# A change to a kernel

A Trainium2 kernel in raw Bass. Each change is traced through the code before it is run; then its result is given, and at the end why.

## The inputs

From the reference program:

~~~python
kernel_name = 'mk_adj_preln_d1_adj_r2_fe6a57'
_drawn_inputs = setup_inputs
def setup_inputs(seed: int=0):
    np.random.seed(seed)
    _w = jnp.asarray
    def _rec_inputs():
        import jax
        import jax.numpy as jnp
        _gk = jax.random.key(seed)
        x = -1.003e-05 + 0.01 * jax.random.normal(jax.random.fold_in(_gk, 1), (8192, 128), jnp.float32)
        _w = (1.0 + jnp.arange(8192, dtype=jnp.float32)) ** (-0.5)
        _w = _w / _w.mean()
        _pij = jnp.clip(0.00195312 * _w[:, None] * _w[None, :], 0.0, 1.0)
        _a = jax.random.uniform(jax.random.fold_in(_gk, 2), (8192, 8192)) < _pij
        adj = _a.astype(jnp.int32)
        return (x, adj)
    x, adj = _rec_inputs()
    def _L0_gnn_setup():
        import jax, jax.numpy as jnp
        import numpy as np
        EPS = 1e-07
        MAX_NORM = 1.0 - 0.001
        ALPHA = 0.2
        NEG_INF = -9000000000000000.0
        def _proj(x, max_norm=MAX_NORM):
            norm = jnp.clip(jnp.linalg.norm(x, axis=-1, keepdims=True), EPS)
            return jnp.where(norm > max_norm, x / norm * max_norm, x)
        def _logmap0(x):
            norm = jnp.clip(jnp.linalg.norm(x, axis=-1, keepdims=True), EPS, 1.0 - EPS)
            return jnp.arctanh(norm) * x / norm
        def _expmap0(v):
            norm = jnp.clip(jnp.linalg.norm(v, axis=-1, keepdims=True), EPS)
            return jnp.tanh(norm) * v / norm
        key = jax.random.key(seed)
        k1, k2, k3 = jax.random.split(key, 3)
        N, D = (6144, 128)
        x = jax.random.normal(k1, (N, D), dtype=jnp.float32) * 0.01
        adj = jax.random.randint(k2, (N, N), 0, 2, dtype=jnp.int32)
        a = jax.random.normal(k3, (2 * D, 1), dtype=jnp.float32) * 0.2
        a = _proj(a, 0.9)
        return {'x': x, 'adj': adj, 'a': a}
    _L0_gnn_all = _L0_gnn_setup()
    _L0_gnn_in = {k: v for k, v in _L0_gnn_all.items() if k in ('a',)}
    del _L0_gnn_all
    return {'x': x, 'adj': adj, 'L0_gnn_a': _L0_gnn_in['a']}
def setup_inputs(seed=0):
    import zlib
    import numpy as np
    out = dict(_drawn_inputs(seed))
    spreads = {}
    factors = {}
    for name, (base, spread) in spreads.items():
        noise = np.random.default_rng([zlib.crc32(name.encode()), seed]).standard_normal(out[name].shape)
        drawn = base * np.exp(spread * noise) if base else spread * noise
        out[name] = jnp.asarray(drawn.astype(out[name].dtype))
    for name, factor in factors.items():
        out[name] = (out[name] * factor).astype(out[name].dtype)
    return out
~~~

## The kernel

This version passes the check below.

~~~python
from contextlib import ExitStack
import concourse.bass as bass
from concourse import mybir
from concourse.bass import ds
ALU = mybir.AluOpType
ACT = mybir.ActivationFunctionType
AX_X = mybir.AxisListType.X
F32 = mybir.dt.float32
BF16 = mybir.dt.bfloat16
I32 = mybir.dt.int32
RMAX = bass.bass_isa.ReduceOp.max
P = 128
def gat_kernel(nc: bass.Bass, x: bass.AP, adj: bass.AP, att: bass.AP, out: bass.AP,
               a8_dram: bass.AP, brow_dram: bass.AP):
    N, D = x.shape
    NT = N // P
    R = 4
    BLK = R * P
    NB = N // BLK
    QW = 2048
    NQ = N // QW
    SQ = QW // P
    ST = N // P
    ORDER = [NQ - 1] + list(range(NQ - 1))
    DV = D + 1
    SLOPE = 0.2
    UP = 1.0 - SLOPE
    LN_EPS = 1e-5
    EPS = 1e-7
    NMAX = 1.0 - 2.0 ** -23
    MAX_NORM = 1.0 - 0.001
    BSC = 2.0 ** -24
    MARGIN = 60.0
    CH = 16
    NCH = NT // CH
    LEAD = 4
    SIGN_AT = [0, 3, 7, 10, 13, 17, 21, 25, 29, 33, 37, 41, 45, 47, 49, 51]
    MAX_AT = [j + 3 for j in SIGN_AT]
    STATS_AT = 55
    SAVE_AT, SQUARE_AT, TANH_AT = 4, 14, 40
    DEN_AT, SEED_AT, NORM_AT, GAIN_AT = 7, 20, 34, 46
    CONSTANTS = (0.5, 1.5)
    C_HALF, C_3HALF = range(2)
    ROOT_MAGIC = 0x5F3759DF
    TINY = 1e-30
    assert NB * BLK == N and D == P and ST % 4 == 0 and len(SIGN_AT) == NQ * R and NB % 2 == 0
    with ExitStack() as ctx:
        def sb(name, shape, dt=F32):
            return ctx.enter_context(nc.sbuf_tensor(name, shape, dt))
        def psum(name, shape, dt=F32):
            return ctx.enter_context(nc.psum_tensor(name, shape, dt))
        def sem(name):
            return ctx.enter_context(nc.semaphore(name))
        adj_sb = sb("adj_sb", [P, R, QW], I32)
        s_sb = sb("s_sb", [P, (NQ + 1) * R * QW], BF16)
        v = sb("v", [P, NT, DV])
        brow = sb("brow", [P, N], BF16)
        junk = sb("junk", [P, QW], BF16)
        a8row = sb("a8row", [P, 2 * BLK])
        t_sb = sb("t_sb", [P, 4, BLK])
        p_sb = sb("p_sb", [P, 4, BLK])
        diag = sb("diag", [P, 2 * BLK], BF16)
        fdiag = sb("fdiag", [P, BLK])
        musum = sb("musum", [P, DV])
        ident = sb("ident", [P, P])
        identb = sb("identb", [P, P], BF16)
        ones = sb("ones", [P, P])
        half = sb("half", [P, 2])
        avec = sb("avec", [P, 2])
        bns = sb("bns", [P, NT, 6])
        st = sb("st", [P, 16, NT])
        a8 = sb("a8", [P, NT])
        nb8 = sb("nb8", [P, NT])
        bias = sb("bias", [P, NT])
        mx = sb("mx", [P, 4])
        mxg = sb("mxg", [P, 4])
        glob = sb("glob", [P, 6])
        tr_a = sb("tr_a", [NT, P])
        tr_b = sb("tr_b", [NT, P], BF16)
        pm = sb("pm", [P, R, NQ])
        rs = sb("rs", [P, 6, R])
        acc_sb = sb("acc_sb", [P, R, DV])
        xb = sb("xb", [P, R, D])
        ob = sb("ob", [P, R, D])
        vb = sb("vb", [P, R, D])
        fs = sb("fs", [P, 12, R])
        sq = sb("sq", [P, R, D])
        con = sb("con", [P, 2, R])
        aoff = st[:, 5, :]
        h_t = s_sb[:, 0:2 * N].bitcast(F32)
        h_sq = adj_sb[:, 0, 0:CH * D].bitcast(F32)
        mb = [psum(f"mb{i}", [P, 512]) for i in range(4)]
        acc = psum("acc", [P, 4 * 512])
        ab_ps = acc[:, 0:2 * NT].rearrange("p (t k) -> p t k", k=2)
        mu_ps = acc[:, 512:512 + DV]
        tr_ps = acc[:, 1024:1024 + 2 * P]
        x_in = [sem(f"x_in{i}") for i in range(NCH)]
        a_in = sem("a_in")
        adj_in = [sem(f"adj_in{r}") for r in range(R)]
        consts = sem("consts")
        v_ones = sem("v_ones")
        stats_ok = sem("stats_ok")
        rstd_ok = sem("rstd_ok")
        sqrt_ok = sem("sqrt_ok")
        h_ok = sem("h_ok")
        norm_ok = sem("norm_ok")
        ht_ps = sem("ht_ps")
        ht_sb = sem("ht_sb")
        ab_ok = sem("ab_ok")
        log_in = sem("log_in")
        log_ok = sem("log_ok")
        fac_ok = sem("fac_ok")
        v_ok = sem("v_ok")
        mu_ok = sem("mu_ok")
        mx_ok = sem("mx_ok")
        mxg_ok = sem("mxg_ok")
        rows_in = sem("rows_in")
        rows_ps = sem("rows_ps")
        rows_sb = sem("rows_sb")
        rows_out = sem("rows_out")
        brow_in = sem("brow_in")
        a8_in = sem("a8_in")
        dve_c = sem("dve_c")
        pool_c = sem("pool_c")
        signs = sem("signs")
        rowmax = sem("rowmax")
        diag_ok = sem("diag_ok")
        fdiag_ok = sem("fdiag_ok")
        flag_used = sem("flag_used")
        d_ok = sem("d_ok")
        masked = sem("masked")
        t_ok = sem("t_ok")
        exp_ok = sem("exp_ok")
        pv_ok = sem("pv_ok")
        acc_out = sem("acc_out")
        rden_ok = sem("rden_ok")
        vb_ok = sem("vb_ok")
        ss_ok = sem("ss_ok")
        seed_ok = sem("seed_ok")
        root_ok = sem("root_ok")
        inv_ok = sem("inv_ok")
        gain_ok = sem("gain_ok")
        tanh_in = sem("tanh_in")
        tanh_ok = sem("tanh_ok")
        xb_in = sem("xb_in")
        ob_ok = sem("ob_ok")
        out_ok = sem("out_ok")
        x_view = x.rearrange("(t p) d -> p t d", p=P)
        block = ctx.enter_context(nc.Block())
        def signs_of(q, r, parity):
            c = (q + (parity if q == NQ - 1 else 0)) * (R * QW) + r * QW
            return s_sb[:, c:c + QW]
        def vd(t):
            return v[:, t, 0:D]
        @block.sync
        def _(sp):
            for c in range(NCH):
                sp.dma_start(v[:, c * CH:(c + 1) * CH, 0:D],
                             x_view[:, c * CH:(c + 1) * CH, :]).then_inc(x_in[c], 16)
            for k in range(2):
                sp.dma_start(avec[:, k:k + 1], att[k * P:(k + 1) * P, :]).then_inc(a_in, 16)
            def load_item(b, k, r, wait):
                if wait is not None:
                    sp.wait_ge(signs, wait)
                q = (k + NQ - 1) % NQ
                sp.dma_start(adj_sb[:, r, :], adj[ds(b * BLK + r * P, P), ds(q * QW, QW)]
                             ).then_inc(adj_in[r], 16)
            sp.wait_ge(norm_ok, 1)
            for r in range(R):
                load_item(0, 0, r, None)
            sp.wait_ge(rows_sb, 2)
            sp.dma_start(a8_dram.rearrange("(t p) -> t p", p=P), tr_a[:, :]).then_inc(rows_out, 16)
            sp.dma_start(brow_dram.rearrange("(t p) -> t p", p=P), tr_b[:, :]).then_inc(rows_out, 16)
            sp.wait_ge(rows_out, 32)
            sp.dma_start(brow[:, :], brow_dram.partition_broadcast(P)).then_inc(brow_in, 16)
            sp.dma_start(a8row[:, 0:BLK], a8_dram[0:BLK].partition_broadcast(P)).then_inc(a8_in, 16)
            for q in range(1, NQ):
                for r in range(R):
                    load_item(0, q, r, R * q + r - R + 1)
            def items(b):
                with sp.Fori(0, NQ) as k:
                    for r in range(R):
                        load_item(b, k, r, k * R + b * (R * NQ) + (r - R + 1))
                if not (isinstance(b, int) and b == 1):
                    sp.wait_ge(t_ok, (b - 1) * ST)
                sp.dma_start(a8row[:, ds(b % 2 * BLK, BLK)],
                             a8_dram[ds(b * BLK, BLK)].partition_broadcast(P)).then_inc(a8_in, 16)
            def rows(t, b):
                return t[ds(b * BLK, BLK), :].rearrange("(r p) d -> p r d", p=P)
            def load_x(b):
                sp.dma_start(xb[:, :, :], rows(x, b)).then_inc(xb_in, 16)
            def store(b):
                sp.wait_ge(ob_ok, b + 1)
                sp.dma_start(rows(out, b), ob[:, :, :]).then_inc(out_ok, 16)
            items(1)
            load_x(0)
            items(2)
            with sp.Fori(3, NB) as b:
                store(b - 3)
                load_x(b - 2)
                items(b)
            for b in range(NB - 3, NB):
                store(b)
                if b + 1 < NB:
                    load_x(b + 1)
            sp.wait_ge(out_ok, 16 * NB)
        @block.gpsimd
        def _(pool):
            nc.gpsimd.memset(ident[:, :], 0.0).then_inc(pool_c, 1)
            nc.gpsimd.memset(ones[:, :], 1.0)
            nc.gpsimd.memset(half[:, 0:1], 0.5)
            nc.gpsimd.memset(half[:, 1:2], -0.5)
            pool.wait_ge(pool_c, 1)
            nc.gpsimd.affine_select(out=ident[:, :], in_=ident[:, :], compare_op=ALU.not_equal, fill=1.0,
                                    base=0, pattern=[[-1, P]], channel_multiplier=1).then_inc(pool_c, 1)
            pool.wait_ge(pool_c, 2)
            nc.gpsimd.tensor_copy(identb[:, :], ident[:, :]).then_inc(consts, 1)
            nc.gpsimd.memset(v[:, :, D:DV], 1.0).then_inc(v_ones, 1)
            for c, value in enumerate(CONSTANTS):
                last = nc.gpsimd.memset(con[:, c, :], value)
            last.then_inc(pool_c, 1)
            pool.wait_ge(mx_ok, 1)
            nc.gpsimd.partition_all_reduce(mxg[:, 0:3], mx[:, 0:3], P, RMAX).then_inc(mxg_ok, 1)
            pool.wait_ge(pool_c, 3)
            G = nc.gpsimd
            dyn = {"base": 3}
            def chain(ins, n):
                ins.then_inc(pool_c, 1)
                pool.wait_ge(pool_c, dyn["base"] + n)
            def over_rows(small):
                return small.unsqueeze(2).broadcast_to([P, R, D])
            def over_tiles(square):
                return square.unsqueeze(1).broadcast_to([P, R, P])
            def diagonals(b, nth):
                pool.wait_ge(d_ok, nth)
                if not (isinstance(nth, int) and nth == 1):
                    pool.wait_ge(flag_used, b)
                half_of = diag[:, ds(b % 2 * BLK, BLK)].rearrange("p (r c) -> p r c", c=P)
                G.tensor_tensor(half_of, over_tiles(identb[:, :]), over_rows(rs[:, 4, :]), ALU.mult
                                ).then_inc(diag_ok, 1)
                G.tensor_tensor(fdiag[:, :].rearrange("p (r c) -> p r c", c=P), over_tiles(ident[:, :]),
                                over_rows(rs[:, 3, :]), ALU.mult).then_inc(fdiag_ok, 1)
            def weighted(done):
                pool.wait_ge(rden_ok, done)
                G.tensor_tensor(vb[:, :, :], acc_sb[:, :, 0:D], over_rows(fs[:, 0, :]), ALU.mult
                                ).then_inc(vb_ok, 1)
            def root(done):
                y, w = fs[:, 4, :], fs[:, 3, :]
                pool.wait_ge(seed_ok, done)
                chain(G.tensor_tensor(fs[:, 1, :], fs[:, 2, :], con[:, C_HALF, :], ALU.mult), 1)
                for k in range(3):
                    chain(G.tensor_tensor(w, y, y, ALU.mult), 4 * k + 2)
                    chain(G.tensor_tensor(w, w, fs[:, 1, :], ALU.mult), 4 * k + 3)
                    chain(G.tensor_tensor(w, con[:, C_3HALF, :], w, ALU.subtract), 4 * k + 4)
                    chain(G.tensor_tensor(y, y, w, ALU.mult), 4 * k + 5)
                G.tensor_tensor(fs[:, 5, :], fs[:, 2, :], y, ALU.mult).then_inc(root_ok, 1)
            ROOT_L, FIN_L = 13, 1
            def finish(done, n0):
                pool.wait_ge(gain_ok, done)
                if not (isinstance(done, int) and done == 1):
                    pool.wait_ge(out_ok, 16 * (done - 1))
                chain(G.tensor_tensor(ob[:, :, :], vb[:, :, :], over_rows(fs[:, 10, :]), ALU.mult), n0 + 1)
                pool.wait_ge(xb_in, 16 * done)
                G.tensor_tensor(ob[:, :, :], ob[:, :, :], xb[:, :, :], ALU.add).then_inc(ob_ok, 1)
            def output(done):
                weighted(done)
                root(done)
                finish(done, ROOT_L)
            diagonals(0, 1)
            diagonals(1, 2)
            output(1)
            diagonals(2, 3)
            base, per = 3 + ROOT_L + FIN_L, ROOT_L + FIN_L
            with pool.Fori(2, NB - 1) as done:
                dyn["base"] = (done - 2) * per + base
                output(done)
                diagonals(done + 1, done + 2)
            for done in (NB - 1, NB):
                dyn["base"] = 3 + (done - 1) * per
                output(done)
        @block.scalar
        def _(act):
            act.wait_ge(stats_ok, 1)
            nc.scalar.activation(st[:, 4, :], st[:, 3, :], ACT.Sqrt).then_inc(sqrt_ok, 1)
            act.wait_ge(rstd_ok, 1)
            for t in range(NT):
                nc.scalar.activation(vd(t), vd(t), ACT.Relu, bias=st[:, 6, t:t + 1],
                                     scale=st[:, 5, t:t + 1]).then_inc(h_ok, 1)
            for g in range(NT // 4):
                act.wait_ge(ht_ps, g + 1)
                nc.scalar.activation(h_t[:, g * 512:(g + 1) * 512], mb[g % 4][:, :], ACT.Copy
                                     ).then_inc(ht_sb, 1)
            act.wait_ge(norm_ok, 1)
            nc.scalar.activation(st[:, 8, :], st[:, 7, :], ACT.Sqrt).then_inc(sqrt_ok, 1)
            act.wait_ge(log_in, 1)
            nc.scalar.activation(st[:, 11, :], st[:, 10, :], ACT.Ln).then_inc(log_ok, 1)
            act.wait_ge(rows_ps, 1)
            nc.scalar.activation(tr_a[:, :], tr_ps[0:NT, 0:P], ACT.Copy).then_inc(rows_sb, 1)
            nc.scalar.activation(tr_b[:, :], tr_ps[0:NT, P:2 * P], ACT.Copy).then_inc(rows_sb, 1)
            def sign(b, k, r, parity):
                q = ORDER[k]
                act.wait_ge(adj_in[r], b * (16 * NQ) + 16 * (k + 1))
                if not isinstance(b, int) or b > 1 or (b == 1 and k > 0):
                    act.wait_ge(masked, (b - 1) * ST + SQ * k)
                if not (isinstance(b, int) and b == 0) and r == 0 and k <= 1:
                    act.wait_ge(rowmax, b * (R * NQ))
                nc.scalar.activation(signs_of(q, r, parity), adj_sb[:, r, :], ACT.Sign, bias=half[:, 1:2]
                                     ).then_inc(signs, 1)
            def exp_step(b, j):
                act.wait_ge(t_ok, b * ST + (j + 1))
                if j >= 4 or not (isinstance(b, int) and b == 0):
                    act.wait_ge(pv_ok, b * ST + (j - 3))
                nc.scalar.activation(p_sb[:, j % 4, :], t_sb[:, j % 4, :], ACT.Exp, bias=bias[:, j:j + 1]
                                     ).then_inc(exp_ok, 1)
            def save_acc(b):
                act.wait_ge(pv_ok, b * ST + ST)
                act.wait_ge(vb_ok, b)
                a = acc[:, ds(b % 2 * 1024, 1024)].rearrange("p (k w) -> p k w", w=512)[:, :, 0:2 * DV]
                for k in range(2):
                    nc.scalar.activation(acc_sb[:, 2 * k:2 * k + 2, :], a[:, k, :].rearrange(
                        "p (r d) -> p r d", d=DV), ACT.Copy).then_inc(acc_out, 1)
            def squares(done):
                act.wait_ge(vb_ok, done)
                for r in range(R):
                    nc.scalar.activation(sq[:, r, :], vb[:, r, :], ACT.Square, accum_out=fs[:, 11, r:r + 1]
                                         ).then_inc(ss_ok, 1)
            def tanh(done):
                act.wait_ge(tanh_in, done)
                nc.scalar.activation(fs[:, 7, :], fs[:, 6, :], ACT.Tanh).then_inc(tanh_ok, 1)
            def act_block(b, parity, items, finish):
                for j in range(ST):
                    if items and j in SIGN_AT:
                        n = SIGN_AT.index(j)
                        sign(b + 1, n // R, n % R, 1 - parity)
                    if finish and j == SAVE_AT:
                        save_acc(b - 1)
                    if finish and j == SQUARE_AT:
                        squares(b)
                    if finish and j == TANH_AT:
                        tanh(b)
                    exp_step(b, j)
            for k in range(NQ):
                for r in range(R):
                    sign(0, k, r, 0)
            act_block(0, 0, True, False)
            with act.Fori(0, NB // 2 - 1) as pair:
                b = pair * 2 + 1
                act_block(b, 1, True, True)
                act_block(b + 1, 0, True, True)
            act_block(NB - 1, 1, False, True)
            save_acc(NB - 1)
            squares(NB)
            tanh(NB)
        @block.vector
        def _(dve):
            links = [0]
            def link(ins):
                links[0] += 1
                ins.then_inc(dve_c, 1)
                dve.wait_ge(dve_c, links[0])
            V = nc.vector
            for t in range(NT):
                if t % CH == 0:
                    dve.wait_ge(x_in[t // CH], 16)
                last = V.bn_stats(bns[:, t, :], vd(t))
            link(last)
            link(V.tensor_tensor(st[:, 0, :], bns[:, :, 1], bns[:, :, 4], ALU.add))
            link(V.tensor_tensor(st[:, 1, :], bns[:, :, 1], bns[:, :, 4], ALU.subtract))
            link(V.tensor_tensor(st[:, 2, :], bns[:, :, 2], bns[:, :, 5], ALU.add))
            link(V.tensor_tensor(st[:, 1, :], st[:, 1, :], st[:, 1, :], ALU.mult))
            link(V.tensor_scalar(st[:, 2, :], st[:, 2, :], 1.0 / D, LN_EPS, ALU.mult, ALU.add))
            V.scalar_tensor_tensor(st[:, 3, :], st[:, 1, :], 0.25, st[:, 2, :], ALU.mult, ALU.add
                                   ).then_inc(stats_ok, 1)
            dve.wait_ge(sqrt_ok, 1)
            link(V.reciprocal(st[:, 5, :], st[:, 4, :]))
            V.scalar_tensor_tensor(st[:, 6, :], st[:, 0, :], -0.5, st[:, 5, :], ALU.mult, ALU.mult
                                   ).then_inc(rstd_ok, 1)
            for c in range(NCH):
                dve.wait_ge(h_ok, (c + 1) * CH)
                hc = v[:, c * CH:(c + 1) * CH, 0:D]
                hs = h_sq.rearrange("p (t d) -> p t d", d=D)
                link(V.tensor_tensor(hs, hc, hc, ALU.mult))
                link(V.tensor_reduce(st[:, 7, c * CH:(c + 1) * CH], hs, AX_X, ALU.add))
            V.tensor_copy(st[:, 0, :], st[:, 7, :]).then_inc(norm_ok, 1)
            dve.wait_ge(sqrt_ok, 2)
            link(V.tensor_scalar(st[:, 8, :], st[:, 8, :], EPS, NMAX, ALU.max, ALU.min))
            link(V.tensor_scalar(st[:, 9, :], st[:, 8, :], -1.0, 1.0, ALU.mult, ALU.add))
            link(V.reciprocal(st[:, 9, :], st[:, 9, :]))
            V.scalar_tensor_tensor(st[:, 10, :], st[:, 8, :], 1.0, st[:, 9, :], ALU.add, ALU.mult
                                   ).then_inc(log_in, 1)
            link(V.tensor_tensor(st[:, 12, :], st[:, 8, :], st[:, 8, :], ALU.mult))
            link(V.tensor_scalar(st[:, 13, :], st[:, 12, :], 1.0 / 13, 1.0 / 11, ALU.mult, ALU.add))
            for k in (9, 7, 5, 3, 1):
                link(V.tensor_tensor(st[:, 13, :], st[:, 13, :], st[:, 12, :], ALU.mult))
                link(V.tensor_scalar(st[:, 13, :], st[:, 13, :], 1.0 / k, None, ALU.add))
            link(V.reciprocal(st[:, 9, :], st[:, 8, :]))
            dve.wait_ge(log_ok, 1)
            link(V.scalar_tensor_tensor(st[:, 14, :], st[:, 11, :], 0.5, st[:, 9, :], ALU.mult, ALU.mult))
            link(V.tensor_scalar(st[:, 15, :], st[:, 8, :], 0.2, None, ALU.is_lt))
            link(V.tensor_tensor(st[:, 13, :], st[:, 13, :], st[:, 14, :], ALU.subtract))
            link(V.tensor_tensor(st[:, 13, :], st[:, 13, :], st[:, 15, :], ALU.mult))
            link(V.tensor_tensor(st[:, 13, :], st[:, 13, :], st[:, 14, :], ALU.add))
            dve.wait_ge(ab_ok, 1)
            link(V.scalar_tensor_tensor(a8[:, :], ab_ps[:, :, 0], UP, st[:, 13, :], ALU.mult, ALU.mult))
            link(V.tensor_tensor(st[:, 1, :], ab_ps[:, :, 1], st[:, 13, :], ALU.mult))
            link(V.tensor_scalar(st[:, 2, :], st[:, 1, :], -1.0, None, ALU.mult))
            link(V.tensor_reduce(mx[:, 0:1], a8[:, :], AX_X, ALU.max))
            link(V.tensor_reduce(mx[:, 1:2], st[:, 1, :], AX_X, ALU.max))
            V.tensor_reduce(mx[:, 2:3], st[:, 2, :], AX_X, ALU.max).then_inc(mx_ok, 1)
            V.tensor_scalar(nb8[:, :], st[:, 1, :], -UP, None, ALU.mult)
            for t in range(NT):
                last = V.tensor_scalar(vd(t), vd(t), st[:, 13, t:t + 1], None, ALU.mult)
            last.then_inc(v_ok, 1)
            dve.wait_ge(mxg_ok, 1)
            link(V.tensor_tensor(glob[:, 5:6], mxg[:, 0:1], mxg[:, 1:2], ALU.add))
            link(V.scalar_tensor_tensor(glob[:, 3:4], mxg[:, 1:2], SLOPE, glob[:, 5:6], ALU.mult, ALU.max))
            link(V.tensor_scalar(glob[:, 0:1], glob[:, 3:4], MARGIN, None, ALU.add))
            link(V.tensor_scalar(glob[:, 1:2], mxg[:, 2:3], -1.0, -1.0, ALU.mult, ALU.add))
            link(V.tensor_tensor(glob[:, 4:5], glob[:, 0:1], glob[:, 1:2], ALU.subtract))
            V.tensor_scalar(aoff, a8[:, :], -1.0, glob[:, 4:5], ALU.mult, ALU.add)
            V.scalar_tensor_tensor(glob[:, 2:3], glob[:, 1:2], -SLOPE, glob[:, 0:1], ALU.mult, ALU.add)
            V.tensor_scalar(bias[:, :], st[:, 1, :], glob[:, 0:1], None, ALU.subtract)
            V.tensor_scalar(st[:, 3, :], st[:, 1, :], glob[:, 1:2], BSC, ALU.subtract, ALU.mult
                            ).then_inc(rows_in, 1)
            def row_max(k, r, parity):
                q = ORDER[k]
                V.tensor_tensor_reduce(junk[:, :], signs_of(q, r, parity), brow[:, q * QW:(q + 1) * QW], 1.0,
                                       -1.0, ALU.mult, ALU.max, pm[:, r, q:q + 1]).then_inc(rowmax, 1)
            dyn = {"base": None}
            def chain(ins, n):
                ins.then_inc(dve_c, 1)
                dve.wait_ge(dve_c, dyn["base"] + n)
            STATS_L, SEED_L = 2, 1
            def row_stats(b, nth, stage, n0):
                if stage == 0:
                    dve.wait_ge(rowmax, nth * (R * NQ))
                    if not (isinstance(nth, int) and nth == 1):
                        dve.wait_ge(fdiag_ok, b)
                    chain(V.tensor_reduce(rs[:, 0, :], pm[:, :, :], AX_X, ALU.max), n0 + 1)
                if stage == 1:
                    V.scalar_tensor_tensor(rs[:, 1, :], rs[:, 0, :], -1.0 / BSC, aoff[:, ds(b * R, R)],
                                           ALU.mult, ALU.add)
                    V.tensor_scalar(rs[:, 3, :], rs[:, 0, :], 0.0, None, ALU.is_le)
                    chain(V.tensor_scalar(rs[:, 2, :], rs[:, 0, :], -SLOPE / BSC, glob[:, 2:3],
                                          ALU.mult, ALU.add), n0 + 2)
                if stage == 2:
                    V.tensor_tensor(rs[:, 4, :], rs[:, 1, :], rs[:, 2, :], ALU.min).then_inc(d_ok, 1)
            def step(b, j):
                dve.wait_ge(masked, b * ST + (j + 1))
                if j >= 4 or not (isinstance(b, int) and b == 0):
                    dve.wait_ge(exp_ok, b * ST + (j - 3))
                V.scalar_tensor_tensor(t_sb[:, j % 4, :], a8row[:, ds(b % 2 * BLK, BLK)], nb8[:, j:j + 1],
                                       mb[j % 4][:, :], ALU.max, ALU.add).then_inc(t_ok, 1)
            def fin_den(done):
                dve.wait_ge(acc_out, done * 2 + 4)
                V.reciprocal(fs[:, 0, :], acc_sb[:, :, D]).then_inc(rden_ok, 1)
            def fin_seed(done, n0):
                dve.wait_ge(ss_ok, done * R)
                chain(V.tensor_scalar(fs[:, 2, :], fs[:, 11, :], TINY, None, ALU.max), n0 + 1)
                V.tensor_scalar(fs[:, 4, :].bitcast(I32), fs[:, 2, :].bitcast(I32), -0.5, float(ROOT_MAGIC),
                                ALU.mult, ALU.add).then_inc(seed_ok, 1)
            def fin_norm(done):
                dve.wait_ge(root_ok, done)
                V.tensor_scalar(fs[:, 6, :], fs[:, 5, :], EPS, None, ALU.max).then_inc(tanh_in, 1)
                V.tensor_scalar(fs[:, 8, :], fs[:, 4, :], 1.0 / EPS, None, ALU.min).then_inc(inv_ok, 1)
            def fin_gain(done):
                dve.wait_ge(tanh_ok, done)
                dve.wait_ge(inv_ok, done)
                V.scalar_tensor_tensor(fs[:, 10, :], fs[:, 7, :], MAX_NORM, fs[:, 8, :], ALU.min, ALU.mult
                                       ).then_inc(gain_ok, 1)
            def dve_block(b, parity, items, finish):
                n = 0
                for j in range(ST):
                    if j == 0:
                        dve.wait_ge(a8_in, b * 16 + 16)
                    if items and j in MAX_AT:
                        k = MAX_AT.index(j)
                        dve.wait_ge(signs, (b + 1) * (R * NQ) + (k + 1))
                        dve.wait_ge(rowmax, (b + 1) * (R * NQ) + k)
                    step(b, j)
                    if items and j in MAX_AT:
                        row_max(k // R, k % R, 1 - parity)
                    if finish and j == DEN_AT:
                        fin_den(b)
                    if finish and j == SEED_AT:
                        fin_seed(b, n)
                        n += SEED_L
                    if finish and j == NORM_AT:
                        fin_norm(b)
                    if finish and j == GAIN_AT:
                        fin_gain(b)
                    if items and STATS_AT <= j < STATS_AT + 3:
                        row_stats(b + 1, b + 2, j - STATS_AT, n)
                if items:
                    n += STATS_L
                return n
            dve.wait_ge(mu_ok, 1)
            V.tensor_copy(musum[:, :], mu_ps).then_inc(acc_out, 4)
            dve.wait_ge(brow_in, 16)
            for k in range(NQ):
                for r in range(R):
                    dve.wait_ge(signs, R * k + r + 1)
                    if R * k + r:
                        dve.wait_ge(rowmax, R * k + r)
                    row_max(k, r, 0)
            dyn["base"] = links[0]
            for stage in range(3):
                row_stats(0, 1, stage, 0)
            dyn["base"] = links[0] + STATS_L
            n = dve_block(0, 0, True, False)
            base, per = dyn["base"] + n, STATS_L + SEED_L
            with dve.Fori(0, NB // 2 - 1) as pair:
                b = pair * 2 + 1
                dyn["base"] = (b - 1) * per + base
                n = dve_block(b, 1, True, True)
                assert n == per
                dyn["base"] = (b - 1) * per + (base + per)
                dve_block(b + 1, 0, True, True)
            dyn["base"] = (NB - 2) * per + base
            n = dve_block(NB - 1, 1, False, True)
            fin_den(NB)
            fin_seed(NB, n)
            fin_norm(NB)
            fin_gain(NB)
        @block.tensor
        def _(pe):
            T = nc.tensor
            pe.wait_ge(consts, 1)
            for g in range(NT // 4):
                pe.wait_ge(h_ok, 4 * g + 4)
                if g >= 4:
                    pe.wait_ge(ht_sb, g - 3)
                for k in range(4):
                    last = T.transpose(mb[g % 4][:, k * P:(k + 1) * P], vd(4 * g + k), ident[:, :])
                last.then_inc(ht_ps, 1)
            pe.wait_ge(a_in, 32)
            for t in range(NT):
                if t % 4 == 0:
                    pe.wait_ge(ht_sb, t // 4 + 1)
                last = T.matmul(ab_ps[:, t, :], h_t[:, t * P:(t + 1) * P], avec[:, :], start=True, stop=True)
            last.then_inc(ab_ok, 1)
            pe.wait_ge(rows_in, 1)
            T.transpose(tr_ps[0:NT, 0:P], a8[:, :], ident[:, :])
            T.transpose(tr_ps[0:NT, P:2 * P], st[:, 3, :], ident[:, :]).then_inc(rows_ps, 1)
            pe.wait_ge(v_ok, 1)
            pe.wait_ge(v_ones, 1)
            for t in range(NT):
                last = T.matmul(mu_ps, ones[:, :], v[:, t, :], start=(t == 0), stop=(t == NT - 1))
            last.then_inc(mu_ok, 1)
            def transpose_step(j, parity, free):
                if free is not None:
                    pe.wait_ge(t_ok, free)
                for r in range(R):
                    last = T.matmul(mb[j % 4][:, r * P:(r + 1) * P],
                                    signs_of(j // SQ, r, parity)[:, j % SQ * P:(j % SQ + 1) * P],
                                    diag[:, parity * BLK + r * P:parity * BLK + (r + 1) * P],
                                    start=True, stop=True)
                last.then_inc(masked, 1)
            def sums_of(r, parity):
                c = parity * 1024 + (r // 2) * 512 + (r % 2) * DV
                return acc[:, c:c + DV]
            def product_step(b, j, parity):
                pe.wait_ge(exp_ok, b * ST + (j + 1))
                for r in range(R):
                    last = T.matmul(sums_of(r, parity), p_sb[:, j % 4, r * P:(r + 1) * P], v[:, j, :],
                                    start=False, stop=True, skip_group_check=True)
                last.then_inc(pv_ok, 1)
            def open_block(b, parity):
                pe.wait_ge(fdiag_ok, b + 1)
                pe.wait_ge(acc_out, b * 2 + 2)
                for r in range(R):
                    last = T.matmul(sums_of(r, parity), fdiag[:, r * P:(r + 1) * P], musum[:, :],
                                    start=(r % 2 == 0), stop=True, skip_group_check=True)
                last.then_inc(flag_used, 1)
            def pe_block(b, parity, last_block):
                open_block(b, parity)
                for j in range(ST):
                    if j + LEAD < ST:
                        transpose_step(j + LEAD, parity, b * ST + (j + 1))
                    elif not last_block:
                        if j + LEAD == ST:
                            pe.wait_ge(diag_ok, b + 2)
                        transpose_step(j + LEAD - ST, 1 - parity, b * ST + (j + 1))
                    product_step(b, j, parity)
            pe.wait_ge(acc_out, 4)
            pe.wait_ge(diag_ok, 1)
            for j in range(LEAD):
                transpose_step(j, 0, None)
            with pe.Fori(0, NB // 2 - 1) as pair:
                pe_block(pair * 2, 0, False)
                pe_block(pair * 2 + 1, 1, False)
            pe_block(NB - 2, 0, False)
            pe_block(NB - 1, 1, True)
def kernel(x, adj, L0_gnn_a):
    import numpy as _np
    import concourse.bacc as _bacc
    from concourse import mybir as _mybir
    from concourse.bass_utils import run_bass_kernel_spmd as _run
    nc = _bacc.Bacc("TRN2", target_bir_lowering=False, num_devices=1)
    arrays, args = {}, []
    for name, value in (("x", x), ("adj", adj), ("att", L0_gnn_a)):
        a = _np.ascontiguousarray(value)
        arrays[f"in_{name}_dram"] = a
        args.append(nc.dram_tensor(f"in_{name}_dram", a.shape, _mybir.dt.from_np(a.dtype), kind="ExternalInput").ap())
    n, d = arrays["in_x_dram"].shape
    args.append(nc.dram_tensor("out_0_dram", (n, d), _mybir.dt.float32, kind="ExternalOutput").ap())
    args.append(nc.dram_tensor("a8_rows_dram", (n,), _mybir.dt.float32, kind="Internal").ap())
    args.append(nc.dram_tensor("b_rows_dram", (n,), _mybir.dt.bfloat16, kind="Internal").ap())
    gat_kernel(nc, *args)
    r = _run(nc, [arrays], core_ids=[0])
    return r.results[0]["out_0_dram"]
~~~

## The check

Each version is built for the chip and then run in the instruction-level simulator with its race detector on. The run must end, and the outputs must be finite and agree with the reference within bounds. A version can fail by a data race, a semaphore race, a deadlock, NaN or inf, wrong values, a read of memory that it has not written, or a refusal by the build. The simulator fills memory that was never written with NaN and refuses most reads of bytes that still belong to an earlier tile.

## Change 1, to the kernel above

~~~diff
--- before.py
+++ after.py
@@ -33,6 +33,8 @@
     MARGIN = 60.0
     CH = 16
     NCH = NT // CH
+    VA = 3
+    VD = NT - VA * R * (NQ - 1)
     LEAD = 4
     SIGN_AT = [0, 3, 7, 10, 13, 17, 21, 25, 29, 33, 37, 41, 45, 47, 49, 51]
     MAX_AT = [j + 3 for j in SIGN_AT]
@@ -87,8 +89,9 @@
         sq = sb("sq", [P, R, D])
         con = sb("con", [P, 2, R])
         aoff = st[:, 5, :]
-        h_t = s_sb[:, 0:2 * N].bitcast(F32)
-        h_sq = adj_sb[:, 0, 0:CH * D].bitcast(F32)
+        u_t = s_sb[:, 0:2 * N].bitcast(F32)
+        junk_p = p_sb[:, 0:2, :].rearrange("p k c -> p (k c)").bitcast(BF16)
+        bnu = ob.rearrange("p r d -> p (r d)")[:, 0:6 * NT].rearrange("p (t k) -> p t k", k=6)
         mb = [psum(f"mb{i}", [P, 512]) for i in range(4)]
         acc = psum("acc", [P, 4 * 512])
         ab_ps = acc[:, 0:2 * NT].rearrange("p (t k) -> p t k", k=2)
@@ -99,18 +102,20 @@
         adj_in = [sem(f"adj_in{r}") for r in range(R)]
         consts = sem("consts")
         v_ones = sem("v_ones")
+        mean_ok = sem("mean_ok")
         stats_ok = sem("stats_ok")
-        rstd_ok = sem("rstd_ok")
         sqrt_ok = sem("sqrt_ok")
-        h_ok = sem("h_ok")
+        relu_act = sem("relu_act")
+        relu_dve = sem("relu_dve")
         norm_ok = sem("norm_ok")
-        ht_ps = sem("ht_ps")
-        ht_sb = sem("ht_sb")
+        ut_ps = sem("ut_ps")
+        ut_sb = sem("ut_sb")
         ab_ok = sem("ab_ok")
         log_in = sem("log_in")
         log_ok = sem("log_ok")
         fac_ok = sem("fac_ok")
-        v_ok = sem("v_ok")
+        v_dve = sem("v_dve")
+        v_act = sem("v_act")
         mu_ok = sem("mu_ok")
         mx_ok = sem("mx_ok")
         mxg_ok = sem("mxg_ok")
@@ -118,7 +123,7 @@
         rows_ps = sem("rows_ps")
         rows_sb = sem("rows_sb")
         rows_out = sem("rows_out")
-        brow_in = sem("brow_in")
+        brow_in = [sem(f"brow_in{q}") for q in range(NQ)]
         a8_in = sem("a8_in")
         dve_c = sem("dve_c")
         pool_c = sem("pool_c")
@@ -165,18 +170,25 @@
                 q = (k + NQ - 1) % NQ
                 sp.dma_start(adj_sb[:, r, :], adj[ds(b * BLK + r * P, P), ds(q * QW, QW)]
                              ).then_inc(adj_in[r], 16)
-            sp.wait_ge(norm_ok, 1)
             for r in range(R):
                 load_item(0, 0, r, None)
+            for r in range(R):
+                load_item(0, 1, r, r + 1)
             sp.wait_ge(rows_sb, 2)
+            sp.dma_start(brow_dram.rearrange("(t p) -> t p", p=P), tr_b[:, :]).then_inc(rows_out, 16)
+            sp.wait_ge(rows_out, 16)
+            def load_brow(q):
+                sp.dma_start(brow[:, q * QW:(q + 1) * QW],
+                             brow_dram[q * QW:(q + 1) * QW].partition_broadcast(P)).then_inc(brow_in[q], 16)
+            load_brow(ORDER[0])
             sp.dma_start(a8_dram.rearrange("(t p) -> t p", p=P), tr_a[:, :]).then_inc(rows_out, 16)
-            sp.dma_start(brow_dram.rearrange("(t p) -> t p", p=P), tr_b[:, :]).then_inc(rows_out, 16)
+            load_brow(ORDER[1])
+            for k in range(2, NQ):
+                load_brow(ORDER[k])
+                for r in range(R):
+                    load_item(0, k, r, R * k + r - R + 1)
             sp.wait_ge(rows_out, 32)
-            sp.dma_start(brow[:, :], brow_dram.partition_broadcast(P)).then_inc(brow_in, 16)
             sp.dma_start(a8row[:, 0:BLK], a8_dram[0:BLK].partition_broadcast(P)).then_inc(a8_in, 16)
-            for q in range(1, NQ):
-                for r in range(R):
-                    load_item(0, q, r, R * q + r - R + 1)
             def items(b):
                 with sp.Fori(0, NQ) as k:
                     for r in range(R):
@@ -280,23 +292,6 @@
                 output(done)
         @block.scalar
         def _(act):
-            act.wait_ge(stats_ok, 1)
-            nc.scalar.activation(st[:, 4, :], st[:, 3, :], ACT.Sqrt).then_inc(sqrt_ok, 1)
-            act.wait_ge(rstd_ok, 1)
-            for t in range(NT):
-                nc.scalar.activation(vd(t), vd(t), ACT.Relu, bias=st[:, 6, t:t + 1],
-                                     scale=st[:, 5, t:t + 1]).then_inc(h_ok, 1)
-            for g in range(NT // 4):
-                act.wait_ge(ht_ps, g + 1)
-                nc.scalar.activation(h_t[:, g * 512:(g + 1) * 512], mb[g % 4][:, :], ACT.Copy
-                                     ).then_inc(ht_sb, 1)
-            act.wait_ge(norm_ok, 1)
-            nc.scalar.activation(st[:, 8, :], st[:, 7, :], ACT.Sqrt).then_inc(sqrt_ok, 1)
-            act.wait_ge(log_in, 1)
-            nc.scalar.activation(st[:, 11, :], st[:, 10, :], ACT.Ln).then_inc(log_ok, 1)
-            act.wait_ge(rows_ps, 1)
-            nc.scalar.activation(tr_a[:, :], tr_ps[0:NT, 0:P], ACT.Copy).then_inc(rows_sb, 1)
-            nc.scalar.activation(tr_b[:, :], tr_ps[0:NT, P:2 * P], ACT.Copy).then_inc(rows_sb, 1)
             def sign(b, k, r, parity):
                 q = ORDER[k]
                 act.wait_ge(adj_in[r], b * (16 * NQ) + 16 * (k + 1))
@@ -339,9 +334,38 @@
                     if finish and j == TANH_AT:
                         tanh(b)
                     exp_step(b, j)
-            for k in range(NQ):
+            act.wait_ge(consts, 1)
+            nc.scalar.activation(glob[:, 5:6], half[:, 0:1], ACT.Sqrt).then_inc(sqrt_ok, 1)
+            for c in range(NCH + 1):
+                for t in range(c * CH, min((c + 1) * CH, NT)):
+                    if t == c * CH:
+                        act.wait_ge(mean_ok, c + 1)
+                    if t % 4 != 3:
+                        nc.scalar.activation(vd(t), vd(t), ACT.Relu, bias=st[:, 6, t:t + 1]).then_inc(relu_act, 1)
+                if c == NCH:
+                    act.wait_ge(stats_ok, 1)
+                    nc.scalar.activation(st[:, 4, :], st[:, 3, :], ACT.Sqrt).then_inc(sqrt_ok, 1)
+                for g in range(max(c - 1, 0) * CH // 4, c * CH // 4):
+                    act.wait_ge(ut_ps, g + 1)
+                    nc.scalar.activation(u_t[:, g * 512:(g + 1) * 512], mb[g % 4][:, :], ACT.Copy
+                                         ).then_inc(ut_sb, 1)
+                    if g == NT // 4 - 4:
+                        act.wait_ge(norm_ok, 1)
+                        nc.scalar.activation(st[:, 8, :], st[:, 7, :], ACT.Sqrt).then_inc(sqrt_ok, 1)
+                    if g == NT // 4 - 3:
+                        act.wait_ge(log_in, 1)
+                        nc.scalar.activation(st[:, 11, :], st[:, 10, :], ACT.Ln).then_inc(log_ok, 1)
+                    if g >= NT // 4 - R:
+                        sign(0, 0, g - (NT // 4 - R), 0)
+            act.wait_ge(rows_ps, 1)
+            nc.scalar.activation(tr_b[:, :], tr_ps[0:NT, P:2 * P], ACT.Copy).then_inc(rows_sb, 1)
+            nc.scalar.activation(tr_a[:, :], tr_ps[0:NT, 0:P], ACT.Copy).then_inc(rows_sb, 1)
+            act.wait_ge(ab_ok, 1)
+            for k in range(1, NQ):
                 for r in range(R):
                     sign(0, k, r, 0)
+                    for t in range(VD + VA * (R * k + r - R), VD + VA * (R * k + r - R + 1)):
+                        nc.scalar.activation(vd(t), vd(t), ACT.Copy, scale=st[:, 13, t:t + 1]).then_inc(v_act, 1)
             act_block(0, 0, True, False)
             with act.Fori(0, NB // 2 - 1) as pair:
                 b = pair * 2 + 1
@@ -359,30 +383,43 @@
                 ins.then_inc(dve_c, 1)
                 dve.wait_ge(dve_c, links[0])
             V = nc.vector
-            for t in range(NT):
-                if t % CH == 0:
-                    dve.wait_ge(x_in[t // CH], 16)
-                last = V.bn_stats(bns[:, t, :], vd(t))
+            for c in range(NCH + 1):
+                cs = slice(c * CH, (c + 1) * CH)
+                if c < NCH:
+                    dve.wait_ge(x_in[c], 16)
+                    for t in range(c * CH, (c + 1) * CH):
+                        last = V.bn_stats(bns[:, t, :], vd(t))
+                    link(last)
+                    link(V.tensor_tensor(st[:, 0, cs], bns[:, cs, 1], bns[:, cs, 4], ALU.add))
+                    V.tensor_scalar(st[:, 6, cs], st[:, 0, cs], -0.5, None, ALU.mult).then_inc(mean_ok, 1)
+                    dve.wait_ge(mean_ok, c + 1)
+                    for t in range(c * CH + 3, (c + 1) * CH, 4):
+                        V.tensor_scalar(vd(t), vd(t), st[:, 6, t:t + 1], 0.0, ALU.add, ALU.max
+                                        ).then_inc(relu_dve, 1)
+                else:
+                    link(V.tensor_tensor(st[:, 1, :], bns[:, :, 1], bns[:, :, 4], ALU.subtract))
+                    link(V.tensor_tensor(st[:, 2, :], bns[:, :, 2], bns[:, :, 5], ALU.add))
+                    link(V.tensor_tensor(st[:, 1, :], st[:, 1, :], st[:, 1, :], ALU.mult))
+                    link(V.tensor_scalar(st[:, 2, :], st[:, 2, :], 1.0 / D, LN_EPS, ALU.mult, ALU.add))
+                    V.scalar_tensor_tensor(st[:, 3, :], st[:, 1, :], 0.25, st[:, 2, :], ALU.mult, ALU.add
+                                           ).then_inc(stats_ok, 1)
+                if c > 0:
+                    for t in range((c - 1) * CH, c * CH):
+                        if t % 4 == 0:
+                            dve.wait_ge(relu_act, (t // 4 + 1) * 3)
+                            dve.wait_ge(relu_dve, t // 4 + 1)
+                        last = V.bn_stats(bnu[:, t, :], vd(t))
             link(last)
-            link(V.tensor_tensor(st[:, 0, :], bns[:, :, 1], bns[:, :, 4], ALU.add))
-            link(V.tensor_tensor(st[:, 1, :], bns[:, :, 1], bns[:, :, 4], ALU.subtract))
-            link(V.tensor_tensor(st[:, 2, :], bns[:, :, 2], bns[:, :, 5], ALU.add))
-            link(V.tensor_tensor(st[:, 1, :], st[:, 1, :], st[:, 1, :], ALU.mult))
-            link(V.tensor_scalar(st[:, 2, :], st[:, 2, :], 1.0 / D, LN_EPS, ALU.mult, ALU.add))
-            V.scalar_tensor_tensor(st[:, 3, :], st[:, 1, :], 0.25, st[:, 2, :], ALU.mult, ALU.add
-                                   ).then_inc(stats_ok, 1)
-            dve.wait_ge(sqrt_ok, 1)
+            link(V.tensor_tensor(st[:, 0, :], bnu[:, :, 1], bnu[:, :, 1], ALU.mult))
+            link(V.tensor_tensor(st[:, 1, :], bnu[:, :, 4], bnu[:, :, 4], ALU.mult))
+            link(V.tensor_tensor(st[:, 2, :], bnu[:, :, 2], bnu[:, :, 5], ALU.add))
+            link(V.tensor_tensor(st[:, 0, :], st[:, 0, :], st[:, 1, :], ALU.add))
+            V.scalar_tensor_tensor(st[:, 7, :], st[:, 0, :], D / 2.0, st[:, 2, :], ALU.mult, ALU.add
+                                   ).then_inc(norm_ok, 1)
+            dve.wait_ge(sqrt_ok, 2)
             link(V.reciprocal(st[:, 5, :], st[:, 4, :]))
-            V.scalar_tensor_tensor(st[:, 6, :], st[:, 0, :], -0.5, st[:, 5, :], ALU.mult, ALU.mult
-                                   ).then_inc(rstd_ok, 1)
-            for c in range(NCH):
-                dve.wait_ge(h_ok, (c + 1) * CH)
-                hc = v[:, c * CH:(c + 1) * CH, 0:D]
-                hs = h_sq.rearrange("p (t d) -> p t d", d=D)
-                link(V.tensor_tensor(hs, hc, hc, ALU.mult))
-                link(V.tensor_reduce(st[:, 7, c * CH:(c + 1) * CH], hs, AX_X, ALU.add))
-            V.tensor_copy(st[:, 0, :], st[:, 7, :]).then_inc(norm_ok, 1)
-            dve.wait_ge(sqrt_ok, 2)
+            dve.wait_ge(sqrt_ok, 3)
+            link(V.tensor_tensor(st[:, 8, :], st[:, 8, :], st[:, 5, :], ALU.mult))
             link(V.tensor_scalar(st[:, 8, :], st[:, 8, :], EPS, NMAX, ALU.max, ALU.min))
             link(V.tensor_scalar(st[:, 9, :], st[:, 8, :], -1.0, 1.0, ALU.mult, ALU.add))
             link(V.reciprocal(st[:, 9, :], st[:, 9, :]))
@@ -400,31 +437,32 @@
             link(V.tensor_tensor(st[:, 13, :], st[:, 13, :], st[:, 14, :], ALU.subtract))
             link(V.tensor_tensor(st[:, 13, :], st[:, 13, :], st[:, 15, :], ALU.mult))
             link(V.tensor_tensor(st[:, 13, :], st[:, 13, :], st[:, 14, :], ALU.add))
+            link(V.tensor_tensor(st[:, 13, :], st[:, 13, :], st[:, 5, :], ALU.mult))
             dve.wait_ge(ab_ok, 1)
-            link(V.scalar_tensor_tensor(a8[:, :], ab_ps[:, :, 0], UP, st[:, 13, :], ALU.mult, ALU.mult))
+            V.scalar_tensor_tensor(a8[:, :], ab_ps[:, :, 0], UP, st[:, 13, :], ALU.mult, ALU.mult)
             link(V.tensor_tensor(st[:, 1, :], ab_ps[:, :, 1], st[:, 13, :], ALU.mult))
             link(V.tensor_scalar(st[:, 2, :], st[:, 1, :], -1.0, None, ALU.mult))
-            link(V.tensor_reduce(mx[:, 0:1], a8[:, :], AX_X, ALU.max))
-            link(V.tensor_reduce(mx[:, 1:2], st[:, 1, :], AX_X, ALU.max))
+            V.tensor_reduce(mx[:, 0:1], a8[:, :], AX_X, ALU.max)
+            V.tensor_reduce(mx[:, 1:2], st[:, 1, :], AX_X, ALU.max)
             V.tensor_reduce(mx[:, 2:3], st[:, 2, :], AX_X, ALU.max).then_inc(mx_ok, 1)
             V.tensor_scalar(nb8[:, :], st[:, 1, :], -UP, None, ALU.mult)
-            for t in range(NT):
-                last = V.tensor_scalar(vd(t), vd(t), st[:, 13, t:t + 1], None, ALU.mult)
-            last.then_inc(v_ok, 1)
             dve.wait_ge(mxg_ok, 1)
+            link(V.tensor_scalar(glob[:, 1:2], mxg[:, 2:3], -1.0, -1.0, ALU.mult, ALU.add))
+            V.tensor_scalar(st[:, 3, :], st[:, 1, :], glob[:, 1:2], BSC, ALU.subtract, ALU.mult
+                            ).then_inc(rows_in, 1)
             link(V.tensor_tensor(glob[:, 5:6], mxg[:, 0:1], mxg[:, 1:2], ALU.add))
             link(V.scalar_tensor_tensor(glob[:, 3:4], mxg[:, 1:2], SLOPE, glob[:, 5:6], ALU.mult, ALU.max))
             link(V.tensor_scalar(glob[:, 0:1], glob[:, 3:4], MARGIN, None, ALU.add))
-            link(V.tensor_scalar(glob[:, 1:2], mxg[:, 2:3], -1.0, -1.0, ALU.mult, ALU.add))
             link(V.tensor_tensor(glob[:, 4:5], glob[:, 0:1], glob[:, 1:2], ALU.subtract))
             V.tensor_scalar(aoff, a8[:, :], -1.0, glob[:, 4:5], ALU.mult, ALU.add)
             V.scalar_tensor_tensor(glob[:, 2:3], glob[:, 1:2], -SLOPE, glob[:, 0:1], ALU.mult, ALU.add)
             V.tensor_scalar(bias[:, :], st[:, 1, :], glob[:, 0:1], None, ALU.subtract)
-            V.tensor_scalar(st[:, 3, :], st[:, 1, :], glob[:, 1:2], BSC, ALU.subtract, ALU.mult
-                            ).then_inc(rows_in, 1)
-            def row_max(k, r, parity):
+            for t in range(VD):
+                last = V.tensor_scalar(vd(t), vd(t), st[:, 13, t:t + 1], None, ALU.mult)
+            last.then_inc(v_dve, 1)
+            def row_max(k, r, parity, product=junk[:, :]):
                 q = ORDER[k]
-                V.tensor_tensor_reduce(junk[:, :], signs_of(q, r, parity), brow[:, q * QW:(q + 1) * QW], 1.0,
+                V.tensor_tensor_reduce(product, signs_of(q, r, parity), brow[:, q * QW:(q + 1) * QW], 1.0,
                                        -1.0, ALU.mult, ALU.max, pm[:, r, q:q + 1]).then_inc(rowmax, 1)
             dyn = {"base": None}
             def chain(ins, n):
@@ -494,18 +532,18 @@
                 if items:
                     n += STATS_L
                 return n
-            dve.wait_ge(mu_ok, 1)
-            V.tensor_copy(musum[:, :], mu_ps).then_inc(acc_out, 4)
-            dve.wait_ge(brow_in, 16)
             for k in range(NQ):
+                dve.wait_ge(brow_in[ORDER[k]], 16)
                 for r in range(R):
                     dve.wait_ge(signs, R * k + r + 1)
-                    if R * k + r:
-                        dve.wait_ge(rowmax, R * k + r)
-                    row_max(k, r, 0)
+                    if R * k + r >= 2:
+                        dve.wait_ge(rowmax, R * k + r - 1)
+                    row_max(k, r, 0, (junk[:, :], junk_p)[r % 2])
             dyn["base"] = links[0]
             for stage in range(3):
                 row_stats(0, 1, stage, 0)
+            dve.wait_ge(mu_ok, 1)
+            V.tensor_copy(musum[:, :], mu_ps).then_inc(acc_out, 4)
             dyn["base"] = links[0] + STATS_L
             n = dve_block(0, 0, True, False)
             base, per = dyn["base"] + n, STATS_L + SEED_L
@@ -526,25 +564,30 @@
         def _(pe):
             T = nc.tensor
             pe.wait_ge(consts, 1)
-            for g in range(NT // 4):
-                pe.wait_ge(h_ok, 4 * g + 4)
-                if g >= 4:
-                    pe.wait_ge(ht_sb, g - 3)
-                for k in range(4):
-                    last = T.transpose(mb[g % 4][:, k * P:(k + 1) * P], vd(4 * g + k), ident[:, :])
-                last.then_inc(ht_ps, 1)
             pe.wait_ge(a_in, 32)
-            for t in range(NT):
-                if t % 4 == 0:
-                    pe.wait_ge(ht_sb, t // 4 + 1)
-                last = T.matmul(ab_ps[:, t, :], h_t[:, t * P:(t + 1) * P], avec[:, :], start=True, stop=True)
+            for g in range(NT // 4 + 2):
+                if g < NT // 4:
+                    pe.wait_ge(relu_act, 3 * g + 3)
+                    pe.wait_ge(relu_dve, g + 1)
+                    if g >= 4:
+                        pe.wait_ge(ut_sb, g - 3)
+                    for k in range(4):
+                        last = T.transpose(mb[g % 4][:, k * P:(k + 1) * P], vd(4 * g + k), ident[:, :])
+                    last.then_inc(ut_ps, 1)
+                if g >= 2:
+                    pe.wait_ge(ut_sb, g - 1)
+                    for t in range(4 * (g - 2), 4 * (g - 1)):
+                        last = T.matmul(ab_ps[:, t, :], u_t[:, t * P:(t + 1) * P], avec[:, :],
+                                        start=True, stop=True)
             last.then_inc(ab_ok, 1)
             pe.wait_ge(rows_in, 1)
             T.transpose(tr_ps[0:NT, 0:P], a8[:, :], ident[:, :])
             T.transpose(tr_ps[0:NT, P:2 * P], st[:, 3, :], ident[:, :]).then_inc(rows_ps, 1)
-            pe.wait_ge(v_ok, 1)
+            pe.wait_ge(v_dve, 1)
             pe.wait_ge(v_ones, 1)
             for t in range(NT):
+                if t >= VD:
+                    pe.wait_ge(v_act, t - VD + 1)
                 last = T.matmul(mu_ps, ones[:, :], v[:, t, :], start=(t == 0), stop=(t == NT - 1))
             last.then_inc(mu_ok, 1)
             def transpose_step(j, parity, free):
~~~

### Trace

1. Hunks in order.
 - Constants: `VA = 3`, `VD = NT - VA*R*(NQ-1)` = 64 - 36 = 28.
 - Aliases: `u_t` replaces `h_t` on `s_sb`, `h_sq` goes, `junk_p` lies on `p_sb[:, 0:2]`, `bnu` lies on `ob`.
 - Semaphores: `mean_ok`, `relu_act`, `relu_dve`, `ut_ps`, `ut_sb`, `v_dve`, `v_act` come in and `brow_in` becomes four. `rstd_ok`, `h_ok`, `ht_ps`, `ht_sb`, `v_ok` go.
 - SP: the `norm_ok` wait goes, items (0,1) load early, `brow` loads in quarters, `a8_dram` is written second.
 - ACT: the prologue moves below the defs and is rewritten per chunk, with signs and v scaling interleaved.
 - DVE: chunked statistics, norm from `bn_stats` of u, rstd folded into `st[:, 13]`, reordered `glob` work, scaling only for t < 28, alternating product buffer, later `musum` copy.
 - PE: transposes and a/b matmuls are pipelined, and mu waits on `v_act`.

2. Do the aliases fit and keep apart? `u_t` covers bf16 columns 0..16383 of 40960. `signs_of(3, r, 0)` starts at 3*8192 = 24576, so the early `sign(0, 0, r, 0)` misses it. `sign(0, 1, 0, 0)` writes column 0, after `act.wait_ge(ab_ok, 1)`, which is posted by the last matmul reading `u_t`. `junk_p` is 2*512 fp32 = 2048 bf16, exactly QW. `bnu` uses 384 of 512 fp32 elements. No tensor is added, so the space is unchanged.

3. Chunk 0 on DVE: after `x_in[0]`, 16 `bn_stats`, link, mean sum into `st[:, 0, 0:16]`, link, `st[:, 6, cs]` with `mean_ok` 1, own wait, then relu on t = 3, 7, 11, 15. ACT waits `mean_ok` 1 and does the 12 other tiles. In-place writes therefore follow the statistics reads. Later chunks write other columns of `st[:, 6]`, so ACT's bias reads are disjoint from them.

4. Counts: before tile t = 4g both PE and DVE wait `relu_act` 3(g+1) and `relu_dve` g+1. ACT goes in t order, three per group: g = 0 gives 3, g = 7 gives 24, g = 15 gives 48. DVE gives one per group. Both match.

5. Can this pipeline lock? ACT at c=1 finishes its relus, then waits `ut_ps` 1..4, which need chunk 0 only. PE at g=2 transposes, then waits `ut_sb` 1, supplied by ACT's g=0. PE at g=4 waits `ut_sb` 1 and chunk 1's relus, already issued by ACT and DVE. At c=4 ACT waits `stats_ok`; DVE reaches it after c=3, whose last wait is `relu_act` 36. ACT g=12 waits `norm_ok`, which needs `relu_act` 48, done at c=3. ACT g=13 waits `log_in`, which needs `sqrt_ok` 3, posted at g=12. DVE then waits `log_ok` (g=13) before `ab_ok`, which needs `ut_sb` 16. PE g=17 waits exactly 16. No cycle.

6. PSUM slots: transposing into `mb[g % 4]` waits `ut_sb` g-3, meaning copy g-4 is complete. `ab_ps` is bank 0 of `acc`, `mu_ps` bank 1, `tr_ps` bank 2. ACT reads `mb` while PE writes a different `mb` or bank 0. DVE reads bank 0 after `ab_ok`, and PE is then held at `rows_in`, which follows those reads. The PSUM page of the Trainium skill makes bank and quadrant the collision unit; no two engines share one here. The `start=True` matmuls in `ab_ps` accumulate nothing across one another, so cleared bits do no harm.

7. Is the arithmetic kept? rstd is positive, so relu((x-m)*rstd) = rstd*u. Sum of squares is M2e + M2o + 64*(me² + mo²); the code has `D / 2.0` times the squared means plus columns 2 and 5. `st[:, 8]` is sqrt of that times `st[:, 5]` before clipping. `st[:, 13]` gains rstd at the end, and a8, b and v all multiply u-based values by it. `aoff` overwrites `st[:, 5]` only later, after linked reads. Values agree.

8. `sqrt_ok` has a new first increment, the dummy Sqrt on `half[:, 0:1]` into `glob[:, 5:6]`. The half memset precedes the `consts` copy on Pool, and each core keeps order on its own partitions; ACT waits `consts`. DVE waits 2 for `st[:, 4]` and 3 for `st[:, 8]`, so neither is met early. DVE's later write of `glob[:, 5:6]` is behind both.

9. Removed links: a8 is written unlinked, but two linked operations follow before `mx` reads it. The first two `mx` columns are unlinked ahead of `mx_ok`; they precede it on one in-order engine, as do the sixteen `bn_stats` before one link. `glob[:, 1:2]` is linked before `st[:, 3]` reads it. `aoff`, `glob[:, 2:3]` and `bias` now come after `rows_in`; their readers are DVE after `rowmax` 16 and ACT after `t_ok`. PE's reads need only a8 and `st[:, 3]`, both before `rows_in`.

10. v scaling: DVE does t = 0..27 after `ab_ok`. ACT does 28 + 3(4k+r-4): (1,0) gives 28..30, (2,0) 40..42, (3,3) 61..63. ACT waited `rows_ps`, behind the final `st[:, 13]` and the `bnu` reads, and `ab_ok`, behind PE's transposes. Total 36 increments; PE's last wait is 63-28+1 = 36. A Copy ACTIVATE with a per-partition scale pointer is a new form. The ScalarE page gives scale as an immediate or pointer, although the tables page mentions special Copy operand handling; some builder risk remains.

11. SP: (0,1,r) waits signs r+1, its slot's previous sign. After `rows_sb` 2, the `brow` write alone raises `rows_out` to 16, so that wait is unambiguous; 32 comes after both. k=2, r=0 waits 5, k=3, r=3 waits 12, each naming the sign that frees the slot. ACT needs only `adj_in` there, so no lock. Every quarter of `brow` has its own semaphore, and DVE waits `brow_in[ORDER[k]]` before reading that quarter.

12. Product buffers: item n waits `rowmax` n-1, so item n-2, the previous user of the same buffer, is done. `junk_p` against exp writes to `p_sb`: ACT's first exp waits `t_ok` 1, and DVE had waited `rowmax` 16 in `row_stats` before that step. Closed.

13. The `musum` copy after `row_stats`: PE waits `acc_out` 4 before main work, and mu needs only ACT and DVE scaling, done independently. ACT's `acc_out` increments come after PE work, so counts cannot mix. `tr_ps` is read by ACT long before `open_block(1)` writes bank 2. `ob` is first written by Pool after `gain_ok`, well after the `bnu` reads. `u_t` and the removed `h_sq` leave no dangling name.

14. Weighing: no fault was found. The riskiest access is `sign(0, 1, r, 0)` over `u_t`, closed by `act.wait_ge(ab_ok, 1)`; next is `junk_p` on `p_sb`, closed by the `rowmax` wait. Residual risk is the builder's view of the Copy scale pointer and of the fp32-to-bf16 bitcast. The forecast is a pass.

Verdict before the run: it passes the check (chance of passing: 87 in 100).

### Result

The version passed the check.

## Why change 1 passed

A near version failed with a semaphore race:

~~~text
SemaphoreRace: DVE (I-2300) waits for semaphore $132 brow_in >= 16, which can be met by SP (I-65) (incremented it to 16) and also by SP (I-76) (incremented it to 48): on hardware the wait may pass after either.
~~~

From that version to this one (the hunks that bear on the fault; 5 others are left out):

~~~diff
--- before.py
+++ after.py
@@ -123,5 +124,5 @@
         rows_sb = sem("rows_sb")
         rows_out = sem("rows_out")
-        brow_in = sem("brow_in")
+        brow_in = [sem(f"brow_in{q}") for q in range(NQ)]
         a8_in = sem("a8_in")
         dve_c = sem("dve_c")
@@ -177,8 +180,9 @@
             def load_brow(q):
                 sp.dma_start(brow[:, q * QW:(q + 1) * QW],
-                             brow_dram[q * QW:(q + 1) * QW].partition_broadcast(P)).then_inc(brow_in, 16)
+                             brow_dram[q * QW:(q + 1) * QW].partition_broadcast(P)).then_inc(brow_in[q], 16)
             load_brow(ORDER[0])
             sp.dma_start(a8_dram.rearrange("(t p) -> t p", p=P), tr_a[:, :]).then_inc(rows_out, 16)
-            for k in range(1, NQ):
+            load_brow(ORDER[1])
+            for k in range(2, NQ):
                 load_brow(ORDER[k])
                 for r in range(R):
@@ -528,10 +534,10 @@
                 return n
             for k in range(NQ):
-                dve.wait_ge(brow_in, 16 * (k + 1))
+                dve.wait_ge(brow_in[ORDER[k]], 16)
                 for r in range(R):
                     dve.wait_ge(signs, R * k + r + 1)
-                    if R * k + r:
-                        dve.wait_ge(rowmax, R * k + r)
-                    row_max(k, r, 0)
+                    if R * k + r >= 2:
+                        dve.wait_ge(rowmax, R * k + r - 1)
+                    row_max(k, r, 0, (junk[:, :], junk_p)[r % 2])
             dyn["base"] = links[0]
             for stage in range(3):
~~~

The most fragile place is the quartered load of `brow`. SP sends four DMAs, and DVE may read a quarter only when that one has landed. The line that keeps this right is `brow_in = [sem(f"brow_in{q}") for q in range(NQ)]`, with `.then_inc(brow_in[q], 16)` and `dve.wait_ge(brow_in[ORDER[k]], 16)`: each semaphore gets one DMA and one wait value.

The near version counted all quarters on one `brow_in` and waited for `16 * (k + 1)`. Its `load_item` waits on `signs`, which ACT raises, so nothing made SP hold a later quarter until DVE had passed its wait or the earlier quarter had landed. The message names that wait, `brow_in >= 16`, and two SP increments, to 16 (I-65) and to 48 (I-76). I-65 is likely the `ORDER[0]` load and I-76 the third.

The deciding rule comes from the message and agrees with the DMA page of the Trainium skill: a DMA's 16 arrives as separate engine increments, so DMAs in flight on one semaphore can fill the count before the first has landed. On a chip that could give stale bytes in `brow` (not run).

The shared `rows_out` escapes this because `sp.wait_ge(rows_out, 16)` stands between its two DMAs. `junk_p` over `p_sb` is held by the `rowmax` wait in `row_stats`, ahead of the first `t_ok`.

The trace in hindsight. The forecast was right. Step 11 decided it: one semaphore per quarter, and a wait between the two `rows_out` writes.
Step 5 is false in "which need chunk 0 only": PE also waits `a_in` 32 and `consts`, and `ut_ps` 4 needs `ut_sb` 1, waited at g=2. It is also false in "whose last wait is `relu_act` 36": `dve.wait_ge(relu_dve, t // 4 + 1)` follows, so the last wait is `relu_dve` 12, which DVE's own earlier work meets. No cycle results.
Step 13 is false in "mu needs only ACT and DVE scaling": PE also waits `v_ones` 1 and, earlier in its queue, `rows_in` 1.
These counts hold: VD 28, 36 increments of `v_act`, sign waits 5 and 12.
Steps 10 and 14 left the builder's view of the Copy scale pointer and of the bitcast open; the pass settles both for build and simulator.

To carry over. When one DMA is split into several whose consumer waits per piece, check that each piece has its own semaphore, or that the issuer issues the next piece on the same semaphore only after the consumer has passed its wait for the one before, or after the one before has landed. A wait on another engine's progress, as on `signs` in the near version, does not order the consumer's wait unless that progress itself follows the consumer's wait.
